# A change to a kernel

A Trainium2 kernel in raw Bass. Each change is traced through the code before it is run; then its result is given, and at the end why.

## The inputs

The reference program's inputs, by name, type and shape:

~~~text
L0_attn_x: float32 [8, 512, 128]
L0_attn_qkv_w: float32 [384, 128]
L0_attn_qkv_b: float32 [384]
L0_attn_proj_w: float32 [128, 128]
L0_attn_proj_b: float32 [128]
L0_ffn_Wqkv: float32 [6, 128, 3072]
L0_ffn_q_scale: float32 [6, 64]
L0_ffn_k_scale: float32 [6, 64]
L0_ffn_Wo: float32 [6, 1024, 128]
L0_ffn_ln_g: float32 [6, 128]
L0_ffn_ln_b: float32 [6, 128]
L0_ffn_W1: float32 [6, 128, 682]
L0_ffn_b1: float32 [6, 682]
L0_ffn_W2: float32 [6, 341, 128]
L0_ffn_b2: float32 [6, 128]
~~~

## The kernel

This version passes the check below. Parts that the changes do not touch are left out, as marked.

~~~python
import numpy as np
import concourse.bass as bass
from concourse import mybir
from contextlib import ExitStack
F32 = mybir.dt.float32
BF16 = mybir.dt.bfloat16
ALU = mybir.AluOpType
ACT = mybir.ActivationFunctionType
AX = mybir.AxisListType
D = 128
B = 8
S = 512
T = S // 128
HEADS = 16
LAYERS = 6
HD = D // HEADS
A_SCALE = 1.0 / float(np.sqrt(HD))
ROWS = 64
WD = 64
INNER = HEADS * WD
WIN = 32
# ... lines 22 to 25 left out
FF = 341
FC = [128, 128, FF - 256]
EPS = 1e-5
NVEC = 9
def flat(ap):
    return ap.rearrange("p a b -> p (a b)")
def program(nc, xT, a_wT, a_b, a_pT, a_pb, a_rope, win_rope, masks, ident_in,
            wqkv, wo, w1, w2, vecs, qk_scale, outT):
    ctx = ExitStack()
    with ctx:
        def sem(name):
            return ctx.enter_context(nc.semaphore(name))
# ... lines 38 to 41 left out
        x1 = sb(ctx, "x1", [128, B, S])
        xres = sb(ctx, "xres", [128, B + 1, S])
        xn = sb(ctx, "xn", [128, B, S])
        ident = sb(ctx, "ident", [128, 128])
# ... lines 46 to 68 left out
        def alone(engine):
            engine.sem_inc(waited, 1)
        def ln_copy(act, src, b0, shift):
            for k in range(2):
                if shift:
                    act.activation(ln_x[0:64, k, :], src[0:64, b0 + k, :], ACT.Copy)
                    act.activation(ln_x[64:128, k, 1:S], src[64:128, b0 + k, 0:S - 1], ACT.Copy).then_inc(ln_x_ready, 1)
                else:
                    act.activation(ln_x[:, k, :], src[:, b0 + k, :], ACT.Copy).then_inc(ln_x_ready, 1)
# ... lines 78 to 100 left out
        def ln_finish(dve, dst, b0, v, gain=None, bias=None):
# ... lines 102 to 107 left out
            if gain is not None:
                for k in range(2):
                    dve.wait_ge(ln_n_ready, v + k + 1 - 2 * B)
                    dve.tensor_scalar(dst[:, b0 + k, :], ln_n[:, k, :], gain, bias, ALU.mult, ALU.add).then_inc(ln_done, 1)
            dve.wait_ge(ln_done, v + 2)
            alone(dve)
# ... lines 114 to 125 left out
        part = ExitStack()
# ... lines 127 to 129 left out
        w_proj_a = sb(part, "w_proj_a", [128, D])
        bias_proj = sb(part, "bias_proj", [128, 1])
# ... lines 132 to 134 left out
        rot_a = sb(part, "rot_a", [128, T, 2 * D])
        rot_b = sb(part, "rot_b", [128, T, 2 * D])
        rest = sb(part, "rest", [128, T, 2 * D])
        qk_st = sb(part, "qk_st", [128, 2, T * HEADS, ROWS], BF16)
        qkT = sb(part, "qkT", [128, 2, 2, HEADS // 2, S], BF16)
        v_a = sb(part, "v_a", [128, 2, T, HEADS, 32])
# ... lines 141 to 143 left out
        mx_T = sb(part, "mx_T", [24, S], BF16)
        pT_a = [sb(part, f"pT_a{k}", [128, 4, S - 128 * k]) for k in range(T)]
        o_a = sb(part, "o_a", [128, 2, S])
        rs_a = sb(part, "rs_a", [128, T, 4])
        ao_t = sb(part, "ao_t", [128, T, D])
        ao_a = sb(part, "ao_a", [128, S])
        s1_psum = ps(part, "s1_psum", [128, 2, S])
        s2_psum = ps(part, "s2_psum", [128, 2, S])
        o_psum = ps(part, "o_psum", [128, 2, S])
        tr_psum = ps(part, "tr_psum", [128, 2, S], BF16)
        m_psum = ps(part, "m_psum", [128, S])
# ... lines 155 to 158 left out
        a_v = sem("a_v")
        a_rota = sem("a_rota")
        a_rotb = sem("a_rotb")
        a_rope_done = sem("a_rope_done")
# ... lines 163 to 168 stand in the diff
        s1_done = sem("s1_done")
        max_done = sem("max_done")
        mx_step = sem("mx_step")
        mt_in = sem("mt_in")
        s2_done = sem("s2_done")
        p_ready = sem("p_ready")
        pv_a = sem("pv_a")
        o_read = sem("o_read")
        ot_a = sem("ot_a")
        rs_ready = sem("rs_ready")
        ao_ready = sem("ao_ready")
        aot_done = sem("aot_done")
        aot_read = sem("aot_read")
        a_out = sem("a_out")
        a_done = sem("a_done")
        UNITS1 = [(0, [0, 1, 2, 3])] + [(1, [0, 1]), (1, [2, 3])] + [(j, [e]) for j in (2, 3) for e in range(4)]
        UNITS2 = [(k, [e]) for k in (0, 1) for e in range(4)] + [(2, [0, 1]), (2, [2, 3])] + [(3, [0, 1, 2, 3])]
        NQ = len(UNITS1)
        NU = 4 * NQ
        LAST = {3: 0, 7: 1, 9: 2, 10: 3}
        def unit(units, p):
            quad = p // NQ
            return (quad // 2, (quad + (units is UNITS2)) % 2) + units[p % NQ]
        Q_PARTS = (slice(0, 3), slice(4, 6), slice(3, 4))
        K_PARTS = (slice(2, 5), slice(1, 6, 4), slice(0, 1))
        MROW = 6 * HD
        def st_part(i, n):
            return qk_st[:, i, :, 0:MROW].rearrange("p t (r d) -> p t r d", d=HD)[:, :, (Q_PARTS, K_PARTS)[i][n], :]
        def by_head(tile, i):
            return tile[:, :, :].rearrange("p j (h d) -> p j h d", d=HD)[:, :, HEADS * i:HEADS * i + HEADS, :]
        def spread(ap, reps):
            return ap.unsqueeze(3).broadcast_to([128, T, HEADS, reps, HD])
        def places(ap):
            return ap.rearrange("p (j h) r d -> p j h r d", h=HEADS)
        def since(engine, semaphore, value):
# ... lines 204 to 222 stand in the diff
                sp.dma_start(x1[:, :, :], xT).then_inc(x_in, 16)
                sp.dma_start(ident[:, :], ident_in).then_inc(const_in, 16)
                sp.dma_start(mask_f[:, :], masks).then_inc(const_in, 16)
                sp.dma_start(w_qkv_a[:, :], a_wT).then_inc(const_in, 16)
                sp.dma_start(bias_a[:, :], a_b.partition_broadcast(128)).then_inc(const_in, 16)
# ... lines 228 to 241 stand in the diff
                pool.memset(mean_w[:, :], 1.0 / D).then_inc(const_ready, 1)
                pool.memset(eps_col[:, :], EPS).then_inc(const_ready, 1)
                pool.memset(v_a[:, :, :, :, :], 1.0).then_inc(const_ready, 1)
                pool.memset(qk_st[:, 0, :, :], 0.0).then_inc(const_ready, 1)
                pool.memset(qk_st[:, 1, :, :], -1.0).then_inc(const_ready, 1)
                pool.wait_ge(const_in, 7 * 16)
# ... lines 248 to 254 stand in the diff
                        pool.tensor_copy(v_a[:, 1 - parity, :, :, 0:HD],
                                         qkv_a[:, :, 2 * D:3 * D].rearrange("p j (h d) -> p j h d", d=HD)).then_inc(a_v, 1)
                    if prep:
                        s = t + 2
                        half = HD // 2
                        qk = qkv_a[:, :, 0:2 * D].rearrange("p j (h d) -> p j h d", d=HD)
                        ra = rot_a[:, :, :].rearrange("p j (h d) -> p j h d", d=HD)
                        rb = rot_b[:, :, :].rearrange("p j (h d) -> p j h d", d=HD)
                        def table(i, lo, hi):
                            return rope_a[:, :, i, lo:hi].unsqueeze(2).broadcast_to([128, T, 2 * HEADS, hi - lo])
                        pool.wait_ge(a_qkv, 4 * s + 4)
                        since(pool, parts_ready, 2 * s)
                        alone(pool)
                        pool.tensor_tensor(ra, qk, table(0, 0, HD), ALU.mult).then_inc(a_rota, 1)
                        pool.tensor_tensor(rb[:, :, :, 0:half], qk[:, :, :, half:HD], table(1, half, HD), ALU.mult).then_inc(a_rotb, 1)
                        pool.tensor_tensor(rb[:, :, :, half:HD], qk[:, :, :, 0:half], table(1, 0, half), ALU.mult).then_inc(a_rotb, 1)
                        pool.wait_ge(a_rota, s + 1)
# ... lines 272 to 278 stand in the diff
                            pool.tensor_tensor(by_head(rest, i), by_head(rot_a, i),
                                               places(st_part(i, 0))[:, :, :, 0, :], ALU.subtract).then_inc(rest_ready, 1)
                        pool.wait_ge(rest_ready, 2 * s + 2)
# ... lines 282 to 289 stand in the diff
                                               places(st_part(i, 1))[:, :, :, 0, :], ALU.subtract).then_inc(parts_ready, 1)
                slots(pool, slot)
            @block.scalar
            def _(act):
                act.wait_ge(x_in, 16)
                act.wait_ge(const_ready, 7)
                with act.Fori(0, B // 2) as pair:
# ... lines 297 to 357 stand in the diff
                    b0 = pair * 2
                    ln_scalar(act, x1, b0, b0 + B, ln_bank)
            @block.tensor
            def _(pe):
                pe.wait_ge(const_in, 7 * 16)
                pe.wait_ge(const_ready, 7)
                with pe.Fori(0, B // 2) as pair:
# ... lines 365 to 395 stand in the diff
                        if one:
                            for i, e in enumerate(es1):
                                ins = nc.tensor.matmul(s1_psum[:, p % 2, w1 * i + w1 - 128:w1 * i + w1], ident_bf[:, :],
                                                       mask_bf[:, 0:128], start=False, stop=e == es1[-1])
                            ins.then_inc(s1_done, 1)
                        if two:
                            for i, e in enumerate(es2):
# ... lines 403 to 420 stand in the diff
                        pe.wait_ge(o_read, 4 * t + quad + 3)
                        if quad == 0 and prep:
                            pe.wait_ge(a_qkv, 4 * (t + 3))
                        elif quad == 0:
                            pe.wait_ge(a_done, t + 1)
                        else:
                            pe.wait_ge(ao_ready, 4 * t + quad + 4)
                        alone(pe)
                        for j in range(T):
                            ins = nc.tensor.transpose(m_psum[:, 128 * j:128 * j + 128], o_a[:, quad % 2, 128 * j:128 * j + 128],
                                                      ident[:, :])
                        ins.then_inc(ot_a, 1)
                    def fill(at, n, g):
                        since(pe, tr_read, fills + at)
                        alone(pe)
                        pr = 4 * g + 2 * (n % 2)
                        for c in range(2):
                            for j in range(T):
                                r = HEADS * j + 2 * (pr + c)
                                ins = nc.tensor.transpose(tr_psum[:, c, 128 * j:128 * j + 128],
# ... lines 441 to 448 stand in the diff
                        ins.then_inc(tr_done, 1)
                    def project(j):
                        if j == 0:
                            pe.wait_ge(a_x, t + 3)
                            since(pe, a_done, t + 1)
                        else:
                            pe.wait_ge(a_qkv, 4 * (t + 2) + j)
# ... lines 456 to 500 stand in the diff
                    b0 = pair * 2
                    ln_tensor(pe, b0 + B, ln_bank)
            @block.vector
            def _(dve):
# ... lines 505 to 507 left out
                with dve.Fori(0, B // 2) as pair:
                    b0 = pair * 2
                    ln_vector(dve, xn, b0, b0, ln_bank)
                dve.sem_inc(a_done, 1)
                dve.sem_inc(ao_ready, 4)
                dve.sem_inc(o_read, 2)
# ... lines 514 to 536 stand in the diff
                        if step % 2 == 0:
                            src = m if step == 0 else rest4
                            ins = dve.tensor_copy(parts[:, :, :, step // 2, :], src)
                        else:
                            src = m if step == 1 else rest4
                            ins = dve.tensor_tensor(rest4, src, parts[:, :, :, step // 2, :], ALU.subtract)
                        ins.then_inc(mx_step, 1)
                    def normalise(quad):
                        g, par = quad // 2, (quad + 1) % 2
                        dve.wait_ge(ot_a, 4 * t + quad + 3)
                        dve.wait_ge(ao_ready, 4 * t + quad + 4)
                        alone(dve)
                        o = m_psum[:, :].rearrange("p (j e d) -> p j e d", j=T, e=4)
                        dve.reciprocal(rs_a[:, :, :], o[:, :, :, HD]).then_inc(rs_ready, 1)
                        dve.wait_ge(rs_ready, 4 * t + quad + 1)
                        alone(dve)
# ... lines 553 to 582 stand in the diff
                    ln_vector(dve, xres, b0, b0 + B, ln_bank)
        part.close()
        part = ExitStack()
# ... lines 586 to 662 left out
        HW = HALF * WD
# ... lines 664 to 673 left out
        def stream(engine, l, step):
            for st in range(STEPS):
                step(HEAD, 0, l * B, st)
            with engine.Fori(1, B) as b:
                for st in range(STEPS):
                    step(BODY, b, l * B + b, st)
            for st in range(LAG):
                step(TAIL, B, l * B + B, st)
        with nc.Block() as block:
            @block.sync
            def _(sp):
                sp.dma_start(rope_base[:, :, :], win_rope).then_inc(base_in, 16)
                with sp.Fori(0, LAYERS) as l:
                    sp.wait_ge(attn_done, l * (B * T) + 1)
                    sp.dma_start(w_qkv[:, :], wqkv[l, :, :]).then_inc(attn_w_in, 16)
                    sp.dma_start(w_o[:, :, :], wo[l, :, :, :]).then_inc(attn_w_in, 16)
                    sp.dma_start(scale_bc[:, :], qk_scale[l, :].partition_broadcast(128)).then_inc(attn_w_in, 16)
                    sp.wait_ge(ffn_done, l * B + B)
                    sp.dma_start(vec[:, :], vecs[l, :, :]).then_inc(ffn_w_in, 16)
                    sp.dma_start(w_1[:, :], w1[l, :, :]).then_inc(ffn_w_in, 16)
                    sp.dma_start(w_2[:, :, :], w2[l, :, :, :]).then_inc(ffn_w_in, 16)
                with sp.Fori(0, B) as b:
                    sp.wait_ge(fin, b + 1)
                    sp.dma_start(outT[:, b, :], x1[:, b, :]).then_inc(out_done, 16)
                sp.wait_ge(out_done, 16 * B)
            @block.gpsimd
            def _(pool):
# ... lines 701 to 707 left out
                with pool.Fori(0, LAYERS) as l:
# ... lines 709 to 711 left out
                    with pool.Fori(0, B) as b:
                        base = (l * B + b) * STEPS
                        for i in range(STEPS):
# ... lines 715 to 717 left out
                            pool.tensor_tensor(flat(rots[:, k, :, :]), flat(rota[:, k, :, :]), flat(rotb[:, k, :, :]),
                                               ALU.add).then_inc(rots_ready, 1)
                            pool.wait_ge(ss_ready, n + 1)
                            alone(pool)
# ... lines 722 to 725 left out
            def _(act):
# ... lines 727 to 729 left out
                def copy_proj(base, i, q):
                    act.wait_ge(proj_done, 4 * (base + i) + q + 1)
                    dst = raw[:, i % 2, q, :] if q < 2 else flat(v_t[:, i % 4, 2 * q - 4:2 * q - 2, :])
                    act.activation(dst, pj_psum[:, q % 2, :], ACT.Copy).then_inc(proj_read, 1)
                def squares(base, i):
                    n = base + i
                    act.wait_ge(proj_read, 4 * n + 4)
                    act.activation(flat(sq[:, i % 2, :, :]), flat(raw[:, i % 2, :, :]), ACT.Square).then_inc(sq_ready, 1)
                def copy_t(base, i, q):
# ... lines 739 to 741 left out
                    act.activation(dst, t_psum[:, :].rearrange("p (c t) -> p c t", c=4), ACT.Copy).then_inc(t_read, 1)
                def exponentials(base, i):
                    act.wait_ge(sub_ready, base + i + 1)
                    act.activation(flat(pe_[:, i % 2, :, :]), flat(pr[:, i % 2, :, :]), ACT.Exp).then_inc(exp_ready, 1)
                def copy_pt(base, i):
                    act.wait_ge(pt_done, base + i + 1)
                    act.activation(pT[:, i % 2, :], t_psum[:, :], ACT.Copy).then_inc(pt_read, 1)
                def copy_ot(base, i):
                    act.wait_ge(ot_done, base + i + 1)
                    act.activation(flat(oT[:, i % 2, :, :]), ow_psum[:, :], ACT.Copy).then_inc(ot_read, 1)
                def copy_xs(b, j):
                    to = WIN + 128 * j
                    lo = 0 if j else 1
                    act.activation(xs[0:64, to:to + 128], xres[0:64, b, 128 * j:128 * j + 128], ACT.Copy)
                    act.activation(xs[64:128, to + lo:to + 128], xres[64:128, b, 128 * j + lo - 1:128 * j + 127],
                                   ACT.Copy).then_inc(xs_ready, 1)
                def step(mode, b, u, st):
                    def run(stage, lag, *more):
                        if runs(mode, st, lag):
                            _, v, i = place(b, u, st, lag)
# ... lines 762 to 803 left out
            def _(pe):
                pe.wait_ge(pad_zero, 5)
                pe.wait_ge(ln_done, 2 * B)
                def proj(base, i, q):
# ... lines 808 to 810 left out
                    if q < 2:
                        at = WIN + 128 * j
                        ins = nc.tensor.matmul(pj_psum[:, q, :], xs[:, at:at + 128], w_qkv[:, col:col + HW],
                                               start=True, stop=True)
                    else:
                        for w in (2 * q - 4, 2 * q - 3):
                            at = 128 * j + WIN * w
                            for par in range(2):
                                cols = w_qkv[:, col:col + HW].rearrange("p (c r d) -> p r c d", r=2, d=WD)[:, par, :, :]
                                to = 256 * (w % 2)
                                ins = nc.tensor.matmul(pj_psum[64 * par:64 * par + 64, q % 2, to:to + 256],
                                                       xs[:, at:at + 64], cols, start=True, stop=True)
                    ins.then_inc(proj_done, 1)
                def t_qk(base, i, q):
# ... lines 825 to 829 left out
                    for c in range(4):
                        ins = nc.tensor.transpose(t_psum[:, 128 * c:128 * c + 128],
                                                  qkn[:, i % 2, q, 128 * c:128 * c + 128], ident[:, :])
                    ins.then_inc(t_done, 1)
                def scores(base, i):
                    j, g = i // 2, i % 2
                    pe.wait_ge(t_read, 2 * (base + i) + 2)
                    first = 128 + (0 if j == 0 else 256)
                    for par in range(2):
                        nc.tensor.matmul(s_psum[:, par, 0:256], ident_bf[:, :], mask_bf[:, first:first + 256],
                                         start=True, stop=False)
                    for par in range(2):
                        r = slice(64 * par, 64 * par + 64)
                        for c in range(4):
                            for w in range(4):
                                ins = nc.tensor.matmul(s_psum[32 * w:32 * w + 32, par, 64 * c:64 * c + 64],
                                                       qT[r, i % 2, c, 32 * w:32 * w + 32],
                                                       kT[r, 4 * g + c, 128 * j + 32 * w:128 * j + 32 * w + 64],
                                                       start=False, stop=c == 3)
                    ins.then_inc(s_done, 1)
                def t_p(base, i):
                    pe.wait_ge(exp_ready, base + i + 1)
                    for c in range(4):
                        ins = nc.tensor.transpose(t_psum[:, 128 * c:128 * c + 128],
                                                  flat(pe_[:, i % 2, 2 * c:2 * c + 2, :]), ident[:, :])
                    ins.then_inc(pt_done, 1)
                def values(base, i, par):
                    n = base + i
                    pe.wait_ge(pt_read, n + 1)
                    pe.wait_ge(proj_read, 4 * n + 6)
                    alone(pe)
                    r = slice(64 * par, 64 * par + 64)
                    for c in range(4):
                        for w in range(4):
                            ins = nc.tensor.matmul(ov_psum[32 * w:32 * w + 32, par, 64 * c:64 * c + 64],
                                                   pT[r, i % 2, 128 * c + 32 * w:128 * c + 32 * w + 32],
                                                   v_t[r, i % 4, w, 64 * c:64 * c + 64], start=True, stop=True)
                    if par:
                        ins.then_inc(pv_done, 1)
# ... lines 869 to 1066 left out
    scale = base[None, :] ** ((t - f(S // 2)) / f(WIN // 2))[:, None]
    c, s = np.cos(ang), np.sin(ang)
    rows = []
# ... lines 1070 to 1112 left out
~~~

## The check

Each version is built for the chip and then run in the instruction-level simulator with its race detector on. The run must end, and the outputs must be finite and agree with the reference within bounds. A version can fail by a data race, a semaphore race, a deadlock, NaN or inf, wrong values, a read of memory that it has not written, or a refusal by the build. The simulator fills memory that was never written with NaN and refuses most reads of bytes that still belong to an earlier tile.

## Change 1, to the kernel above

~~~diff
--- before.py
+++ after.py
@@ -163,6 +163,7 @@
         part1_ready = sem("part1_ready")
         rest_ready = sem("rest_ready")
         part2_ready = sem("part2_ready")
+        part2_again = sem("part2_again")
         parts_ready = sem("parts_ready")
         tr_done = sem("tr_done")
         tr_read = sem("tr_read")
@@ -204,19 +205,29 @@
             if not (isinstance(value, int) and value < 1):
                 engine.wait_ge(semaphore, value)
         def fills_before(t):
-            return 0 if isinstance(t, int) and t < -1 else 10 * t + 14
+            if isinstance(t, int) and t < 0:
+                return (0, 4)[t + 2]
+            if isinstance(t, int) and t == B - 1:
+                return 10 * t + 9
+            return 10 * t + 13
         def slots(engine, slot):
-            slot(-2, 0, True, False, False)
-            slot(-1, 1, True, True, False)
+            slot(-2, 0, (True, False, False), (True, False))
+            slot(-1, 1, (True, True, False), (True, True))
             with engine.Fori(0, B // 2 - 1) as pair:
-                slot(pair * 2, 0, True, True, True)
-                slot(pair * 2 + 1, 1, True, True, True)
-            slot(B - 2, 0, False, True, True)
-            slot(B - 1, 1, False, False, True)
-        FILL_AT = (1, 3, 5, 7)
-        PROJ_AT = (2, 4, 6, 8)
+                slot(pair * 2, 0, (True, True, True), (True, True))
+                slot(pair * 2 + 1, 1, (True, True, True), (True, True))
+            slot(B - 2, 0, (False, True, True), (False, True))
+            slot(B - 1, 1, (False, False, True), (False, False))
+        HEAD_UNITS = 13
+        PROJ_AT = (13, 14, 16, 17)
+        LAST_MAXIMA_AT = 13
+        FILL_AT = (14, 16, 18, 20)
         MAXIMA_AT = NU // 2 + 7
-        PART1_AT = 20
+        PART1_AT = 26
+        PART2_AT = 33
+        LAST_FILL_AT = (37, 39, 41, 43)
+        OUT_AT = 7
+        OUT_T_AT, PROJ_OUT_AT = NU + 9, NU + 11
         with nc.Block() as block:
             @block.sync
             def _(sp):
@@ -228,14 +239,18 @@
                 sp.dma_start(w_proj_a[:, :], a_pT).then_inc(const_in, 16)
                 sp.dma_start(bias_proj[:, :], a_pb).then_inc(const_in, 16)
                 sp.dma_start(rope_a[:, :, :, :], a_rope).then_inc(const_in, 16)
-                def slot(t, parity, prep, one, two):
+                def slot(t, parity, now, after):
+                    _, one, two = now
+                    def place_maxima(at, buf, g):
+                        sp.wait_ge(tr_read, fills_before(t) + at + 1)
+                        for par in range(2):
+                            r = ROWS * par + MROW
+                            sp.dma_start(qkT[r:r + 3, buf, 0, 4 * g:4 * g + 4, :],
+                                         mx_T[12 * par:12 * par + 12, :]).then_inc(mt_in, 16)
+                    if two:
+                        place_maxima(0, parity, 1)
                     if one:
-                        for g in range(2):
-                            sp.wait_ge(tr_read, fills_before(t) + (5, 9 if prep else 6)[g])
-                            for par in range(2):
-                                r = 64 * par + MROW
-                                sp.dma_start(qkT[r:r + 3, 1 - parity, 0, 4 * g:4 * g + 4, :],
-                                             mx_T[12 * par:12 * par + 12, :]).then_inc(mt_in, 16)
+                        place_maxima(two + 4, 1 - parity, 0)
                 slots(sp, slot)
             @block.gpsimd
             def _(pool):
@@ -248,7 +263,8 @@
                 pool.tensor_copy(ident_bf[:, :], ident[:, :]).then_inc(const_ready, 1)
                 pool.tensor_copy(mask_bf[:, :], mask_f[:, :]).then_inc(const_ready, 1)
                 pool.wait_ge(const_ready, 7)
-                def slot(t, parity, prep, one, two):
+                def slot(t, parity, now, after):
+                    prep, one, two = now
                     if one:
                         pool.wait_ge(ao_ready, 4 * t + 4)
                         alone(pool)
@@ -272,7 +288,7 @@
                         pool.wait_ge(a_rotb, 2 * s + 2)
                         alone(pool)
                         pool.tensor_tensor(rot_a[:, :, :], rot_a[:, :, :], rot_b[:, :, :], ALU.add).then_inc(a_rope_done, 1)
-                        pool.wait_ge(part1_ready, 2 * s + 2)
+                        pool.wait_ge(part1_ready, 6 * s + 2)
                         pool.wait_ge(a_rope_done, s + 1)
                         alone(pool)
                         for i in range(2):
@@ -282,8 +298,7 @@
                         alone(pool)
                         for i in range(2):
                             pool.tensor_copy(places(st_part(i, 1))[:, :, :, 0, :], by_head(rest, i)).then_inc(part2_ready, 1)
-                            pool.tensor_copy(places(st_part(i, 1))[:, :, :, 1, :], by_head(rest, i)).then_inc(part2_ready, 1)
-                        pool.wait_ge(part2_ready, 4 * s + 4)
+                        pool.wait_ge(part2_ready, 2 * s + 2)
                         alone(pool)
                         for i in range(2):
                             pool.tensor_tensor(places(st_part(i, 2))[:, :, :, 0, :], by_head(rest, i),
@@ -297,61 +312,69 @@
                     b0 = pair * 2
                     ln_scalar(act, x1, b0, b0, ln_bank)
                 act.wait_ge(ln_done, B)
-                def slot(t, parity, prep, one, two):
+                def slot(t, parity, now, after):
+                    prep, one, two = now
                     fills = fills_before(t)
-                    late = 5 * one
                     def read_fill(at, n, buf, g):
                         act.wait_ge(tr_done, fills + at + 1)
                         pr = 4 * g + 2 * (n % 2)
                         act.activation(qkT[:, buf, n // 2, pr:pr + 2, :], tr_psum[:, :, :], ACT.Copy).then_inc(tr_read, 1)
-                    def read_maxima(g):
-                        act.wait_ge(tr_done, fills + (5, 9 if prep else 6)[g])
-                        since(act, mt_in, 32 * (2 * t + 2 + g))
+                    def read_maxima(at, before):
+                        act.wait_ge(tr_done, fills + at + 1)
+                        since(act, mt_in, 32 * before)
                         act.activation(mx_T[:, :], tr_psum[0:24, 0, :], ACT.Copy).then_inc(tr_read, 1)
-                    def read_output(quad):
-                        act.wait_ge(pv_a, 16 * t + 4 * quad + 8)
-                        act.wait_ge(ot_a, 4 * t + quad + 1)
+                    def read_output(u, quad):
+                        act.wait_ge(pv_a, 16 * t + 16 * u + 4 * quad + 8)
+                        act.wait_ge(ot_a, 4 * t + 4 * u + quad + 1)
                         alone(act)
                         act.activation(o_a[:, quad % 2, :], o_psum[:, quad % 2, :], ACT.Copy).then_inc(o_read, 1)
+                    def exponentials(u, p):
+                        _, _, k, es = unit(UNITS2, p)
+                        n, w, quad = len(es), 128 * (T - k), p // NQ
+                        act.wait_ge(s2_done, t * NU + (u * NU + p + 1))
+                        act.wait_ge(pv_a, 16 * t + (16 * u + 4 * quad + k + 1))
+                        alone(act)
+                        act.activation(flat(pT_a[k][:, es[0]:es[0] + n, :]), s2_psum[:, p % 2, 0:n * w], ACT.Exp,
+                                       scale=A_SCALE).then_inc(p_ready, 1)
+                    def first_parts(i, r):
+                        if i == 0 and r == 0:
+                            act.wait_ge(a_rope_done, t + 3)
+                            alone(act)
+                        act.activation(places(st_part(i, 0))[:, :, :, r, :], by_head(rot_a, i), ACT.Copy).then_inc(part1_ready, 1)
                     if prep:
                         since(act, a_proj, 4 * (t + 2))
                         alone(act)
                         act.activation(xa[:, :], xn[:, t + 2, :], ACT.Copy).then_inc(a_x, 1)
-                    for p in range(NU):
-                        if two:
-                            _, _, k, es = unit(UNITS2, p)
-                            n, w, quad = len(es), 128 * (T - k), p // NQ
-                            if quad and p % NQ == 2:
-                                read_output(quad - 1)
-                            act.wait_ge(s2_done, t * NU + p + 1)
-                            act.wait_ge(pv_a, 16 * t + 4 * quad + k + 1)
+                    for P in range(HEAD_UNITS, NU + HEAD_UNITS):
+                        u, p = P // NU, P % NU
+                        if (two, after[1])[u]:
+                            exponentials(u, p)
+                        if two and P >= NQ + 1 and P % NQ == 1:
+                            read_output(0, P // NQ - 1)
+                        if two and P == LAST_MAXIMA_AT:
+                            read_maxima(0, 2 * t + 1)
+                        if one and P - 1 in FILL_AT:
+                            n = FILL_AT.index(P - 1)
+                            read_fill(two + n, n, 1 - parity, 1)
+                        if one and P == MAXIMA_AT + 1:
+                            read_maxima(two + 4, 2 * t + 2)
+                        if prep and PART1_AT <= P < PART1_AT + 4:
+                            r = P - PART1_AT - 1
+                            if P == PART1_AT:
+                                first_parts(0, 0)
+                                first_parts(1, 0)
+                            elif r < 2:
+                                first_parts(r, 1)
+                            else:
+                                first_parts(0, 2)
+                                first_parts(1, 2)
+                        if prep and P - 1 in LAST_FILL_AT:
+                            n = LAST_FILL_AT.index(P - 1)
+                            read_fill(two + 5 * one + n, n, parity, 0)
+                        if two and P == OUT_T_AT + 1:
+                            act.wait_ge(aot_done, t + 1)
                             alone(act)
-                            act.activation(flat(pT_a[k][:, es[0]:es[0] + n, :]), s2_psum[:, p % 2, 0:n * w], ACT.Exp,
-                                           scale=A_SCALE).then_inc(p_ready, 1)
-                        if one and p - 1 in FILL_AT:
-                            n = FILL_AT.index(p - 1)
-                            read_fill(n, n, 1 - parity, 1)
-                        if one and p == MAXIMA_AT + 1:
-                            read_maxima(0)
-                        if prep and p == PART1_AT:
-                            act.wait_ge(a_rope_done, t + 3)
-                            alone(act)
-                            for i in range(2):
-                                for r in range(3):
-                                    ins = act.activation(places(st_part(i, 0))[:, :, :, r, :], by_head(rot_a, i), ACT.Copy)
-                                ins.then_inc(part1_ready, 1)
-                    if prep:
-                        for n in range(3):
-                            read_fill(late + n, n, parity, 0)
-                    if one:
-                        read_maxima(1)
-                    if two:
-                        read_output(3)
-                    if prep:
-                        read_fill(late + 3 + one, 3, parity, 0)
-                    if two:
-                        act.wait_ge(aot_done, t + 1)
-                        act.activation(ao_a[:, :], m_psum[:, :], ACT.Copy).then_inc(aot_read, 1)
+                            act.activation(ao_a[:, :], m_psum[:, :], ACT.Copy).then_inc(aot_read, 1)
                 slots(act, slot)
                 act.wait_ge(a_done, B + 1)
                 with act.Fori(0, B // 2) as pair:
@@ -365,31 +388,34 @@
                     b0 = pair * 2
                     ln_tensor(pe, b0, ln_bank)
                 pe.wait_ge(ln_done, B)
-                def slot(t, parity, prep, one, two):
-                    fills, late = fills_before(t), 5 * one
+                def slot(t, parity, now, after):
+                    prep, one, two = now
+                    fills = fills_before(t)
                     def rows(par):
                         return slice(ROWS * par, ROWS * par + ROWS)
-                    def scores(p):
+                    def scores(u, p):
+                        one, two = (now[1:], after)[u]
+                        par = (parity + u) % 2
                         if one:
                             g1, par1, j, es1 = unit(UNITS1, p)
                             w1 = 128 * (j + 1)
                             if p % (2 * NQ) == 0:
-                                since(pe, tr_read, fills + 4 * g1)
-                            since(pe, max_done, t * NU + (NU + p - 1))
+                                since(pe, tr_read, fills + (two + 4 if g1 else slot_fills))
+                            since(pe, max_done, t * NU + (u * NU + NU + p - 1))
                         if two:
                             g2, par2, k, es2 = unit(UNITS2, p)
                             w2 = 128 * (T - k)
                             if p % (2 * NQ) == 0:
-                                pe.wait_ge(mt_in, 32 * (2 * t + g2 + 1))
-                            pe.wait_ge(p_ready, t * NU + p + 1)
+                                pe.wait_ge(mt_in, 64 * t + (64 * u + 32 * g2 + 32))
+                            pe.wait_ge(p_ready, t * NU + (u * NU + p + 1))
                         alone(pe)
                         if one:
-                            q, k_ = (qkT[rows(par1), 1 - parity, i, :, :] for i in range(2))
+                            q, k_ = (qkT[rows(par1), 1 - par, i, :, :] for i in range(2))
                             for i, e in enumerate(es1):
                                 nc.tensor.matmul(s1_psum[:, p % 2, w1 * i:w1 * i + w1], q[:, 4 * g1 + e, 128 * j:128 * j + 128],
                                                  k_[:, 4 * g1 + e, 0:w1], start=i == 0, stop=False)
                         if two:
-                            q, k_ = (qkT[rows(par2), parity, i, :, :] for i in range(2))
+                            q, k_ = (qkT[rows(par2), par, i, :, :] for i in range(2))
                             for i, e in enumerate(es2):
                                 nc.tensor.matmul(s2_psum[:, p % 2, w2 * i:w2 * i + w2], k_[:, 4 * g2 + e, 128 * k:128 * k + 128],
                                                  q[:, 4 * g2 + e, 128 * k:S], start=i == 0, stop=False)
@@ -403,18 +429,18 @@
                                 ins = nc.tensor.matmul(s2_psum[:, p % 2, w2 * i:w2 * i + 128], mask_bf[:, 0:128],
                                                        ident_bf[:, :], start=False, stop=e == es2[-1])
                             ins.then_inc(s2_done, 1)
-                    def values(last):
+                    def values(u, last):
                         quad, k = last // NQ, LAST[last % NQ]
                         g, par = quad // 2, (quad + 1) % 2
                         if quad == 0 and k == 0:
-                            pe.wait_ge(a_v, t + 1)
+                            pe.wait_ge(a_v, t + (u + 1))
                         if k == 0:
-                            pe.wait_ge(o_read, 4 * t + quad + 1)
-                        pe.wait_ge(p_ready, t * NU + last + 3)
+                            pe.wait_ge(o_read, 4 * t + (4 * u + quad + 1))
+                        pe.wait_ge(p_ready, t * NU + (u * NU + last + 3))
                         alone(pe)
                         for e in range(4):
                             ins = nc.tensor.matmul(o_psum[32 * e:32 * e + 32, quad % 2, 128 * k:S],
-                                                   v_a[:, parity, k, 8 * g + 2 * e + par, :], pT_a[k][:, e, :],
+                                                   v_a[:, (parity + u) % 2, k, 8 * g + 2 * e + par, :], pT_a[k][:, e, :],
                                                    start=k == 0, stop=k == T - 1)
                         ins.then_inc(pv_a, 1)
                     def output(quad):
@@ -441,8 +467,8 @@
                                                           qk_st[:, n // 2, r:r + 2, :], ident_bf[:, :])
                         ins.then_inc(tr_done, 1)
                     def transpose_maxima(g):
-                        since(pe, tr_read, fills + (4, 8 if prep else 5)[g])
-                        pe.wait_ge(mx_step, 5 * (2 * t + g + 3))
+                        since(pe, tr_read, fills + (0 if g else two + 4))
+                        pe.wait_ge(mx_step, 10 * t + (10 if g else 15))
                         alone(pe)
                         for j in range(T):
                             ins = nc.tensor.transpose(tr_psum[0:24, 0, 128 * j:128 * j + 128], mx_st[:, j, :], ident_bf[:, :])
@@ -456,45 +482,42 @@
                         alone(pe)
                         nc.tensor.matmul(m_psum[:, 0:3 * D], xa[:, 128 * j:128 * j + 128], w_qkv_a[:, :],
                                          start=True, stop=True).then_inc(a_proj, 1)
-                    for p in range(NU):
-                        if one or two:
-                            scores(p)
-                        if two and p >= 2 and (p - 2) % NQ in LAST:
-                            values(p - 2)
-                        if two and p >= NQ and p % NQ == 4:
-                            output(p // NQ - 1)
-                        if one and p in FILL_AT:
-                            fill(FILL_AT.index(p), FILL_AT.index(p), 1)
-                        if prep and p in PROJ_AT:
-                            project(PROJ_AT.index(p))
-                        if one and p == MAXIMA_AT:
+                    slot_fills = two + 5 * one + 4 * prep
+                    for P in range(HEAD_UNITS, NU + HEAD_UNITS):
+                        u, p = P // NU, P % NU
+                        if any((now[1:], after)[u]):
+                            scores(u, p)
+                        v, last = (P - 2) // NU, (P - 2) % NU
+                        if (two, after[1])[v] and last % NQ in LAST:
+                            values(v, last)
+                        if prep and P in PROJ_AT:
+                            project(PROJ_AT.index(P))
+                        if two and P >= NQ + OUT_AT and P % NQ == OUT_AT:
+                            output(P // NQ - 1)
+                        if two and P == LAST_MAXIMA_AT:
+                            transpose_maxima(1)
+                        if one and P in FILL_AT:
+                            n = FILL_AT.index(P)
+                            fill(two + n, n, 1)
+                        if one and P == MAXIMA_AT:
                             transpose_maxima(0)
-                    if prep:
-                        pe.wait_ge(parts_ready, 2 * (t + 3))
-                        fill(late + 0, 0, 0)
-                    if two:
-                        values(NU - 2)
-                    if prep:
-                        fill(late + 1, 1, 0)
-                    if two:
-                        values(NU - 1)
-                    if prep:
-                        fill(late + 2, 2, 0)
-                    if one:
-                        transpose_maxima(1)
-                    if two:
-                        output(3)
-                    if prep:
-                        fill(late + 3 + one, 3, 0)
-                    if two:
-                        pe.wait_ge(ao_ready, 4 * t + 8)
-                        alone(pe)
-                        for j in range(T):
-                            ins = nc.tensor.transpose(m_psum[:, 128 * j:128 * j + 128], ao_t[:, j, :], ident[:, :])
-                        ins.then_inc(aot_done, 1)
-                        pe.wait_ge(aot_read, t + 1)
-                        alone(pe)
-                        nc.tensor.matmul(m_psum[:, :], w_proj_a[:, :], ao_a[:, :], start=True, stop=True).then_inc(a_out, 1)
+                        if prep and P in LAST_FILL_AT:
+                            n = LAST_FILL_AT.index(P)
+                            if n == 0:
+                                pe.wait_ge(parts_ready, 2 * t + 6)
+                                pe.wait_ge(part1_ready, 6 * t + 18)
+                                pe.wait_ge(part2_again, 2 * t + 6)
+                            fill(two + 5 * one + n, n, 0)
+                        if two and P == OUT_T_AT:
+                            pe.wait_ge(ao_ready, 4 * t + 8)
+                            alone(pe)
+                            for j in range(T):
+                                ins = nc.tensor.transpose(m_psum[:, 128 * j:128 * j + 128], ao_t[:, j, :], ident[:, :])
+                            ins.then_inc(aot_done, 1)
+                        if two and P == PROJ_OUT_AT:
+                            pe.wait_ge(aot_read, t + 1)
+                            alone(pe)
+                            nc.tensor.matmul(m_psum[:, :], w_proj_a[:, :], ao_a[:, :], start=True, stop=True).then_inc(a_out, 1)
                 slots(pe, slot)
                 pe.wait_ge(a_done, B + 1)
                 with pe.Fori(0, B // 2) as pair:
@@ -514,23 +537,31 @@
                 dve.sem_inc(ot_a, 2)
                 dve.sem_inc(p_ready, 2)
                 dve.sem_inc(pv_a, 4)
-                def slot(t, parity, prep, one, two):
-                    def maximum(p):
+                def slot(t, parity, now, after):
+                    prep, one, two = now
+                    def maximum(u, p):
                         g, par, j, es = unit(UNITS1, p)
                         n, w = len(es), 128 * (j + 1)
-                        dve.wait_ge(s1_done, t * NU + (NU + p + 1))
+                        dve.wait_ge(s1_done, t * NU + (u * NU + NU + p + 1))
+                        if p % (2 * NQ) == 0:
+                            since(dve, mx_step, 10 * t + (10 * u + 5 * g + 5))
                         alone(dve)
                         at = 4 * par + es[0]
                         dve.tensor_reduce(mx_a[:, g, j, at:at + n], s1_psum[:, p % 2, 0:n * w].rearrange("p (e w) -> p e w", w=w),
                                           AX.X, ALU.max).then_inc(max_done, 1)
-                    def split_maxima(g, step):
-                        n = 2 * t + 2 + g
+                    def split_maxima(u, g, step):
+                        n = 2 * t + 2 * u + g
                         m = mx_a[:, g, :, :].rearrange("p j (a e) -> p j a e", e=4)
                         rest4 = mx_rest[:, :, :].rearrange("p j (a e) -> p j a e", e=4)
                         parts = mx_st[:, :, :].rearrange("p j (a c e) -> p j a c e", a=2, c=3)
                         if step == 0:
-                            since(dve, tr_done, fills_before(t) + (-1, 5)[g])
-                            dve.wait_ge(max_done, (t + 1) * NU + 2 * NQ * (g + 1))
+                            if g == 0:
+                                since(dve, tr_done, fills_before(t) + two)
+                            elif not (isinstance(t, int) and t == -1):
+                                dve.wait_ge(tr_done, fills_before(t) + two + 4 * one + 1)
+                            else:
+                                dve.wait_ge(tr_done, fills_before(t) + 5)
+                            dve.wait_ge(max_done, t * NU + (u * NU + 2 * NQ * (g + 1)))
                         else:
                             dve.wait_ge(mx_step, 5 * n + step)
                         alone(dve)
@@ -553,30 +584,34 @@
                         dst = ao_t[:, :, 64 * g:64 * g + 64].rearrange("p j (e a d) -> p j e a d", a=2, d=HD)[:, :, :, par, :]
                         dve.tensor_tensor(dst, o[:, :, :, 0:HD], rs_a[:, :, :].unsqueeze(3).broadcast_to([128, T, 4, HD]),
                                           ALU.mult).then_inc(ao_ready, 1)
-                    since(dve, mx_step, 5 * (2 * t + 2))
-                    for p in range(NU):
-                        if two and p >= NQ and p % NQ == 5:
-                            normalise(p // NQ - 1)
-                        if one:
-                            maximum(p)
-                            if 0 <= p - 2 * NQ < 5:
-                                split_maxima(0, p - 2 * NQ)
-                        if prep and p - 1 in PROJ_AT:
-                            j = PROJ_AT.index(p - 1)
+                    for P in range(HEAD_UNITS, NU + HEAD_UNITS):
+                        u, p = P // NU, P % NU
+                        if two and P > NQ + OUT_AT and P % NQ == OUT_AT + 1:
+                            normalise(P // NQ - 1)
+                        if (one, after[0])[u]:
+                            maximum(u, p)
+                        if after[1] and 0 <= P - NU - 1 < 5:
+                            split_maxima(1, 1, P - NU - 1)
+                        if one and 0 <= P - 2 * NQ < 5:
+                            split_maxima(1, 0, P - 2 * NQ)
+                        if prep and P in PROJ_AT:
+                            j = PROJ_AT.index(P)
                             if j == 0:
                                 since(dve, a_v, t + 2)
                             dve.wait_ge(a_proj, 4 * (t + 2) + j + 1)
                             alone(dve)
                             dve.tensor_tensor(qkv_a[:, j, :], m_psum[:, 0:3 * D], bias_a[:, :], ALU.add).then_inc(a_qkv, 1)
-                    if one:
-                        for step in range(5):
-                            split_maxima(1, step)
-                    if two:
-                        normalise(3)
-                        dve.wait_ge(a_out, t + 1)
-                        alone(dve)
-                        dve.scalar_tensor_tensor(x1[:, t, :], m_psum[:, :], bias_proj[:, :], x1[:, t, :],
-                                                 ALU.add, ALU.add).then_inc(a_done, 1)
+                        if prep and P == PART2_AT:
+                            dve.wait_ge(part2_ready, 2 * t + 6)
+                            alone(dve)
+                            for i in range(2):
+                                part = places(st_part(i, 1))
+                                dve.tensor_copy(part[:, :, :, 1, :], part[:, :, :, 0, :]).then_inc(part2_again, 1)
+                        if two and P == PROJ_OUT_AT:
+                            dve.wait_ge(a_out, t + 1)
+                            alone(dve)
+                            dve.scalar_tensor_tensor(x1[:, t, :], m_psum[:, :], bias_proj[:, :], x1[:, t, :],
+                                                     ALU.add, ALU.add).then_inc(a_done, 1)
                 slots(dve, slot)
                 with dve.Fori(0, B // 2) as pair:
                     b0 = pair * 2
~~~

### Trace

**Step 1. Hunks in order.**
- Semaphores: `part2_again` is added.
- Tables: `fills_before` is recounted. `slots` passes `now` and `after`. `HEAD_UNITS`, `LAST_FILL_AT`, `PART2_AT`, `OUT_T_AT` and `PROJ_OUT_AT` are new, and `FILL_AT`, `PROJ_AT` and `PART1_AT` move.
- sync: `place_maxima` writes rows 48 to 50 and 112 to 114 of `qkT`; it waits on `tr_read` and increments `mt_in`.
- gpsimd: the `part1_ready` wait becomes `6 * s + 2`; the second copy of part 1 of `qk_st` goes, and the `part2_ready` wait becomes `2 * s + 2`.
- scalar: one loop P = 13..56 holds exponentials, output reads, maxima and fill reads, first parts and the `ao_a` copy.
- tensor: the same loop holds scores, values, projections, fills, maxima, outputs and the final projection. `scores` at a group's start waits on `tr_read`.
- vector: the same loop holds maxima, splits, normalisation, projection adds, the part-1 duplicate and the final add.

**Step 2. Unit numbers.** `UNITS1` has 1 + 2 + 8 = 11 entries, so NQ = 11 and NU = 44. P runs 13..56. P = 13..43 gives u = 0 with p = 13..43, and P = 44..56 gives u = 1 with p = 0..12. Each slot finishes its own units and starts 13 of the next slot's.

**Step 3. Do the fill counts agree?** Slot -2 has prep only: 4 fills. Slot -1: 5 + 4 = 9. A middle slot: 1 + 5 + 4 = 10. Slot B-2: 6. Hence the starts are 0, 4, 13, 10t + 13, and for B-1 10(B-2) + 13 + 6 = 10(B-1) + 9. All match `fills_before`. The tensor order inside a slot is maxima 1 (P = 13), fills at 14 to 20, maxima 0 (29), last fills at 37 to 43. The indices `0`, `two + n`, `two + 4`, `two + 5 * one + n` follow that order.

**Step 4. Can `mx_a` or `mx_st` be overwritten early?** In slot -1 `split_maxima(1, 0, ...)` runs at P = 22..26 with n = 0, leaving `mx_step` at 5. `maximum(1, 0)` at P = 44 waits for -10 + 15 = 5. The group 1 split runs at 45..49 and leaves 10, the value that `maximum(0, 22)` of slot 0 asks for. For `mx_st`, slot 0 waits `tr_done` ≥ 13 + 1, the completion of the group 1 transpose, before rewriting it. These reuses are ordered by `since(dve, tr_done, fills_before(t) + two)` and the `mx_step` waits.

**Step 5. Is the new part-1 duplicate ordered?** Pool writes place 0 with `part2_ready`; vector waits `2 * t + 6`, equal to 2s + 2 for s = t + 2, then `dve.tensor_copy(part[:, :, :, 1, :], part[:, :, :, 0, :])`. Both operands are SBUF bf16. The tensor engine waits `part2_again` ≥ 2t + 6 before the first last fill. Slot -2 gives 2 on each, and two increments exist. For part 0, scalar adds one per `first_parts` call, 6 a slot; pool takes the first two (place 0 for both i), and tensor takes all with `6 * t + 18`.

**Step 6. Slot -2 by hand.** `now` is (True, False, False), `after` is (True, False). Scalar does no exponentials, so it reads last fills at P = 38, 40, 42, 44, and `tr_read` reaches 4. At P = 44 tensor `scores(1, 0)` has one = True, two = False, and waits `tr_read` ≥ 0 + 4. Scalar reaches its fourth read freely, so this slot passes.

**Step 7. Slot -1, last fill against first score unit.** Here `now` is (True, True, False) and `after` is (True, True); fills = 4 and `slot_fills` = 0 + 5 + 4 = 9. Scalar's reads in this slot are at P = 15, 17, 19, 21 (four), 30 (maxima 0), and 38, 40, 42. With the 4 from slot -2 that makes `tr_read` = 12. The ninth fill is issued by tensor at P = 43, and `P - 1 in LAST_FILL_AT` puts its read at scalar's P = 44.

Can scalar get there? Its P = 44 body begins with `if (two, after[1])[u]: exponentials(u, p)`. u is 1 and `after[1]` is True, so `exponentials(1, 0)` precedes `read_fill`. It waits `s2_done` ≥ -44 + (44 + 0 + 1) = 1. Its `pv_a` wait is -16 + 17 = 1, already met by `dve.sem_inc(pv_a, 4)`.

**Step 8. Who raises `s2_done` to 1?** Only `scores` with two = True increments it. In slot -1 with u = 0 two is False, so the first such call is `scores(1, 0)` at tensor P = 44. There `one` is True, p % 22 = 0 and g1 = 0, so before any matmul it runs `since(pe, tr_read, fills + (two + 4 if g1 else slot_fills))`, a wait for 4 + 9 = 13. `slot_fills` comes from the enclosing slot, so the local rebinding of `two` does not alter it.

**Step 9. Is there another source for either count?** `tr_read` is incremented only by scalar's `read_fill` and `read_maxima`. The presets printed on vector cover `a_done`, `ao_ready`, `o_read`, `ot_a`, `p_ready` and `pv_a`, neither of these two. A spare `tr_read` would also break the fill protocol of `since(pe, tr_read, fills + at)`. The Trainium skill's overview says that each engine has its own instruction stream, synchronised only through semaphores; its PSUM page gives scalar's queue as strict FIFO, so the `read_fill` behind the blocked exponential cannot overtake it. Tensor waits for `tr_read` 13, which scalar supplies after `exponentials(1, 0)`; scalar waits for `s2_done` 1, which tensor supplies after that wait. The cycle closes on every timing.

**Step 10. Could the remaining places fail earlier?** `mt_in` for `scores(1, 0)` needs -64 + 96 = 32; sync's two DMAs after the fifth read of slot -1 supply it, so this wait is not the blocker. `qkT` group 1 fills in slot 0 would follow scalar's own `s2_done` waits. Projections at 13, 14, 16, 17 precede the first output at 18 on `m_psum`; outputs at 18, 29, 40, 51 precede 53 and 55. None of these fails ahead of P = 44 in slot -1.

**Step 11. Weighing.** The count tables, the split maxima and the duplicate part all close. The order of scalar's P = 44 body does not: the last fill read stands behind an exponential whose scores need that read. The cycle is certain and met in slot -1, before any slot produces output. The run is expected to hang there.

Verdict before the run: it deadlocks (chance of passing: 3 in 100).

### Result

The version deadlocked.

~~~text
DeadlockException: Deadlock detected!
simulate(): machine quiescent with 5 timeline(s) still parked — deadlock:
  Core 0: PE waits for ACT, ACT waits for PE.
  The program has branches, so an instruction said to be still to come may never run.
  Core 0: PE is stuck at I-2032 (EventSemaphore, just before kernel.py:415): tr_read (Sem126) is 12 and must be >= 13. ACT I-360 (Activation, kernel.py:321) would add 1, but comes 3 instructions after I-357, where ACT is stuck; 27 more instructions would add to it.
  Core 0: ACT is stuck at I-357 (EventSemaphore, just before kernel.py:337): s2_done (Sem131) is 0 and must be >= 1. PE I-2043 (Matmult, kernel.py:429) would add 1, but comes 11 instructions after I-2032, where PE is stuck; 175 more instructions would add to it.
  Core 0: PL is stuck at I-188 (RegisterAlu, just before kernel.py:284): a_qkv (Sem115) is 8 and must be >= 12. DVE I-5083 (TensorTensor, kernel.py:603) would add 1, but comes 44 instructions after I-5006, where DVE is stuck; 7 more instructions would add to it.
  Core 0: DVE is stuck at I-5006 (EventSemaphore, just before kernel.py:550): s1_done (Sem127) is 44 and must be >= 45. PE I-2042 (Matmult, kernel.py:424) would add 1, but comes 10 instructions after I-2032, where PE is stuck; 131 more instructions would add to it.
  Core 0: SP is stuck at I-75 (DMACopy, kernel.py:248): tr_read (Sem126) is 12 and must be >= 14. ACT I-360 (Activation, kernel.py:321) would add 1, but comes 3 instructions after I-357, where ACT is stuck; 27 more instructions would add to it.
~~~

## Trying a fix

Steps 7 to 9 found it: `tr_read` 12 of 13, `s2_done` 0 of 1. `LAST_FILL_AT` must end at 42, putting its read at P = 43. A second slip: reads at P = 23, 34, 45, 56 skip batch 0's quad 0; remainder 2 gives 13, 24, 35, 46.

~~~diff
--- before.py
+++ after.py
@@ -226,5 +226,5 @@
         PART1_AT = 26
         PART2_AT = 33
-        LAST_FILL_AT = (37, 39, 41, 43)
+        LAST_FILL_AT = (36, 38, 40, 42)
         OUT_AT = 7
         OUT_T_AT, PROJ_OUT_AT = NU + 9, NU + 11
@@ -350,5 +350,5 @@
                         if (two, after[1])[u]:
                             exponentials(u, p)
-                        if two and P >= NQ + 1 and P % NQ == 1:
+                        if two and P >= NQ + 1 and P % NQ == 2:
                             read_output(0, P // NQ - 1)
                         if two and P == LAST_MAXIMA_AT:
~~~

The last fill read then precedes `exponentials(1, 0)`, and its fill at 42 follows `PART2_AT` = 33. Output reads cover quads 0 to 3 inside each slot, before the outputs at 18, 29, 40 and 51; slot B-1 no longer asks for a quad 4, whose `pv_a` count of 136 exceeds the total of 132. Fill counts stay. The remaining risk is a race in left-out lines or an ordering that the deadlock hid. Chance of passing: 83 in 100.

The patched version passed the check.

The run confirms the two patched lines together, though neither was tested alone; the patched version was not run on a chip. The patch cures both hangs and adds no wait. Each last fill comes one unit earlier and each output read one unit later; quad 0's output read moves from the previous slot's end to P = 13. "`LAST_FILL_AT` must end at 42" is too strong: placing `read_fill` ahead of `exponentials` would also break the cycle.

## Why change 1 failed

A queue must not wait, ahead of one of its own increments, for a count that another queue raises only after seeing that increment. This comes from the code's waits. Before the change, a slot's last reads were queued before the next slot's units began.

The second fault, hidden by the first, has its own rule: a rotated guard must give each quad exactly one read. The old loop read at `p % NQ == 2` and took quad 3 after the loop. The changed remainder 1 first meets quad 0 at P = 12, outside the range 13..56. At P = 56 the call stands for the next slot's quad 0, but the guard `two` belongs to the present slot: false in slot -1, true in slot B-1 where no next unit exists. That hang was not run by itself.

A chip would hang on the first cycle too: the Trainium skill's PSUM page gives ScalarE's queue as strict FIFO, and only semaphores link the engines.

The trace in hindsight. The verdict was right, and by the real cause. Steps 7 to 9 decided it and hold. The result bears out step 9's claim that no other increment closes the gap, and step 6's claim that slot -2 passes. Step 10 listed the outputs but did not test the `read_output` calls that feed them: the failing text omits quad 0 in slot -1 and asks for a quad too many in slot B-1. Both lie outside step 10's claim, which stops at P = 44 of slot -1. The patched version has neither fault. Step 10's remark on group 1 fills of `qkT` was not worked through; the passing run is consistent with it, but the failing run stopped first.

To carry over. When a software-pipelined loop is rotated so that one slot starts the next slot's units, list, at the iteration where the new unit begins, the order of each queue's waits and increments, and check that each read of the old slot on which the new unit's start depends comes before the reader's own wait on that unit. Other reads may come later: in the patched version quad 3's output read at P = 46 follows `exponentials(1, 0)` at P = 44. Then check guarded calls at the first and last slots.
